# A change to a kernel

A Trainium2 kernel in raw Bass. Each change is traced through the code before it is run; then its result is given, and at the end why.

## The kernel

This version passes the check below. Parts that the changes do not touch are left out, as marked.

~~~python
import concourse.bass as bass
from concourse import mybir
from contextlib import ExitStack
B, T, D, H, DH = 16, 64, 128, 16, 8
TOK = B * T
G = 4
GB = B // G
GT = GB * T
NJ = GT // 128
SP_ = H // 2
TERMS = 6
Q_PART = (0, 0, 0, 1, 1, 2)
K_PART = (0, 1, 2, 0, 1, 0)
# ... lines 14 to 16 left out
STRIDE = 4
K16 = T // STRIDE
# ... lines 19 to 25 left out
CST = 397
# ... lines 27 to 37 left out
ATT = ["sa", "ca", "l1", "l2", "l3"]
# ... lines 39 to 41 left out
STACK = {"sa": 0, "l1": 1, "l2": 0, "l3": 1}
# ... lines 43 to 45 left out
WC_OF = {"sa": 0, "ca": 1, "l1_upd": 2, "l1_res": 3, "f": 4, "l1": 8}
# ... lines 47 to 49 left out
X_IN = {"sa": "x0", "ca": "x1", "f": "x2", "l1": "x3", "l2": "x4", "g": "x5", "l3": "x6"}
X_OUT = {"sa": "x1", "ca": "x2", "f": "x3", "l1": "x4", "l2": "x5"}
OWN = {"q": ["q_parts"], "m": ["m_row"], "av": ["divide"], "flip": ["attT"], "z": ["scale"], "flip_x": ["ln"],
       "h": ["gelu"], "y": ["x6"], "ms": ["floor"], "out": ["fin"]}
TURNS = {"s": ["max"], "k": ["k_parts"], "v": ["v_even", "v_odd"], "ctx_rows": ["ctx_normed"],
         "weights": ["weights_kept"]}
def timetable():
    jobs, tail = {}, {}
    def add(engine, cost, step, name="", g=0, i=0, after=()):
        jobs[step, name, g, i] = (engine, cost, [k if len(k) == 4 else k + (0,) * (4 - len(k)) for k in after])
        return (step, name, g, i)
    groups = range(G)
    for n, (name, t) in enumerate((("x", 3), ("w1", 4), ("cols", 5), ("consts", 6), ("ctx", 8), ("w2", 12), ("w3", 16),
                                   ("rest", 18))):
        add(f"load{n}", t, "load", name)
    def load(name):
        return ("load", name, 0, 0)
    w0 = add("pe", 2.6, "weights", i=0, after=[load("w2")])
    w0k = add("dve", .6, "weights_kept", i=0, after=[w0])
    w1 = add("pe", 2.0, "weights", i=1, after=[load("w3")])
    add("dve", .6, "weights_kept", i=1, after=[w1])
    w2 = add("pe", .8, "weights", i=2, after=[w0k, load("w3")])
# ... lines 72 to 83 stand in the diff
    add("sp", .7, "k_rows", i=1, after=[zs[-1]])
    add("dve", .9, "key_mask", after=[load("rest")])
    add("sp", 1.3, "km_stack", after=[("key_mask", ""), zs[-1]])
    band = add("dve", 3.3, "band", after=[load("rest")])
    add("dve", 1., "gammas", after=[load("w3")])
    cms = add("act", 2., "ctx_ms", after=[load("rest")])
    crs = add("pool", .4, "ctx_rs", after=[cms])
# ... lines 91 to 112 stand in the diff
                after += [("ctx_normed", "", g)]
            if name == "ca":
                after += [rep]
            v = add("pe", .9, "v", name, g, after=after + v_free + [("v_base", "", 0, V_BASE[name])])
# ... lines 117 to 123 stand in the diff
    for g in groups:
        k = add("pe", .45, "ctx_rows", "", g, after=[ctx_scaled, ("v", "l2", g), ("k", "l2", g)])
        add("act", .3, "ctx_normed", "", g, after=[k])
    keys_of("l3", [("t", "l1", g, GB - 1) for g in groups], [("av", "l1", g, GB - 1) for g in groups])
    for g in groups:
        k = load("x")
        def attention(name, k):
            k = add("pe", .45, "q", name, g, after=[k, load("w2" if name != "sa" else "w1")])
            q_parts = k = add("act", .75, "q_parts", name, g, after=[k])
            k = add("dve", .35, "q_rest", name, g, after=[k])
# ... lines 134 to 140 stand in the diff
            if name == "l3":
                stacked.append(band)
                sq = add("act", .35, "x_sq", name, g, after=[("x6", "g", g)])
                ms = add("pe", .2, "ms", name, g, after=[sq, q_parts])
                floored = [add("dve", .2, "floor", name, g, after=[ms])]
            else:
                floored, maxes = [], []
                for i in range(S_UNITS[name]):
                    s = add("pe", 1.7 if name == "ca" else .7, "s", name, g, i, after=stacked)
                    maxes.append(add("dve", .65, "max", name, g, i, after=[s]))
                k = add("dve", .3, "max_parts", name, g, after=maxes)
                k = add("pe", .2, "m", name, g, after=[k])
                k = add("act", .2, "m_row", name, g, after=[k])
                stacked = [add("sp", .7, "m_stack", name, g, after=[k])] + ([k_rows[name]] if name in k_rows else [])
# ... lines 155 to 161 stand in the diff
                               + ([("v_odd", name, g)] if name != "ca" else []) + (avs[-1:] or floored)))
            k = add("dve", .6, "divide", name, g, after=avs)
            k = add("pe", .45, "flip", name, g, after=[k])
            return add("act", .3, "attT", name, g, after=[k])
        def norm(name, k):
            k = add("pe", 2.6 if name == "f" else 1.3, "z", name, g, after=[k, ("weights_kept", "", 0, 3)])
            k = add("act", .4, "var", name, g, after=[k])
# ... lines 169 to 175 stand in the diff
                k = add("act", .8, "gelu", name, g, i, after=[h] + (
                    [("k_low", "l2", gg) for gg in groups] + [("ctx_normed", "", gg) for gg in groups]
                    + [("kc_rows", ""), ("k_rows", "", 0, 1)] if name == "f" else [("k_low", "l3", g)]))
            return k
        k = norm("sa", attention("sa", k))
        k = norm("ca", attention("ca", k))
        k = norm("f", hidden("f", k))
        k = norm("l1", attention("l1", k))
        k = norm("l2", attention("l2", k))
# ... lines 185 to 187 left out
        k = attention("l3", k)
# ... lines 189 to 192 left out
    for k, (_, _, after) in jobs.items():
        for x in after:
            users.setdefault(x, []).append(k)
    def way(k):
# ... lines 197 to 203 stand in the diff
        best = None
        for k in ready:
            step, name, g, i = k
            engine, cost, after = jobs[k]
            need = list(after)
            if step in TURNS and len(turns) >= 2:
                need += [(r,) + turns[-2][1:] for r in TURNS[turns[-2][0]] if (r,) + turns[-2][1:] in jobs]
            if step == "t" and len(ts) >= 2:
                need.append(("exp",) + ts[-2][1:])
            if step == ("square" if name == "l3" else "exp"):
                u = ts.index(("t",) + k[1:])
                if u >= P_SLOTS:
                    need.append(("av",) + ts[u - P_SLOTS][1:])
            if step == "exp":
                same = [x for x in ts if x[1] == "l3"]
                u = same.index(("t",) + k[1:]) if name == "l3" else 0
                if u >= 2:
                    need.append(("square",) + same[u - 2][1:])
# ... lines 222 to 233 stand in the diff
        ready.remove(k)
        ready |= {u for u in users.get(k, []) if u in waiting and all(x in end for x in jobs[u][2])}
        if k[0] in TURNS:
            turns.append(k)
# ... lines 238 to 244 stand in the diff
for k_ in ORDER:
    SEEN[k_[0]] = NTH[k_] = SEEN.get(k_[0], 0) + 1
TURN = [k_ for k_ in ORDER if k_[0] in TURNS]
T_ORDER = [k_ for k_ in ORDER if k_[0] == "t"]
L3_ORDER = [k_ for k_ in T_ORDER if k_[1] == "l3"]
def nth(step, name="", g=0, i=0):
    return NTH[step, name, g, i]
def nth_all(step, name=""):
    return max(n for k, n in NTH.items() if k[:2] == (step, name))
def nth_of_layer(step, name, g, i=0):
# ... lines 255 to 257 left out
def own_before(step, name, g, i=0):
    mine = [k for k in ORDER if k[0] in OWN and k[2] == g and not (k[0] == "av" and k[3])]
    n = mine.index((step, name, g, i))
# ... lines 261 to 264 left out
def turn(step, name, g, i=0):
    n = TURN.index((step, name, g, i))
    return n % 2, (readers(TURN[n - 2]) if n >= 2 else [])
def build(nc, a, out):
    F, BF = mybir.dt.float32, mybir.dt.bfloat16
    ALU, ACT, AX = mybir.AluOpType, mybir.ActivationFunctionType, mybir.AxisListType
    ctx = ExitStack()
    with ctx:
        def sb(name, shape, dt=F):
            return ctx.enter_context(nc.sbuf_tensor(f"{name}_sb", shape, dt))
        sems = {}
        def sem(name):
            if name not in sems:
                sems[name] = ctx.enter_context(nc.semaphore(name))
            return sems[name]
        W = sb("W", [128, len(MATS), 128])
        V = sb("V", [128, len(COLS)])
        def mat(n):
            return W[:, MATS.index(n), :]
        def col(n):
            return V[:, COLS.index(n):COLS.index(n) + 1]
        x_buf = [sb("xa", [128, TOK]), sb("xb", [128, TOK])]
        ctxT = sb("ctxT", [128, TOK])
        hid = sb("hid", [128, F_CHUNKS, TOK])
        k_full = hid[:, 0, :].rearrange("p (g n) -> p g n", g=G)
        k_rest = hid[:, 1, :].rearrange("p (g n) -> p g n", g=G)
        k_ones = hid[0:4, 2, :].bitcast(BF).rearrange("p (e n) -> p e n", e=2)
        cn = hid[:, 3, :].rearrange("p (n d) -> p n d", d=128)
# ... lines 293 to 298 stand in the diff
        fin = q_full
        q_stack = sb("q_stack", [128, G, SP_, GT], BF)
        k_stack = [sb(f"k_stack{i}", [128, SP_, 2, TOK], BF) for i in range(2)]
        kc_stack = sb("kc_stack", [128, SP_, 2, K16 * B], BF)
        ctx_rep = (k_stack[1][:, :, :, :].rearrange("p s e n -> p (s e n)").bitcast(F)[:, 0:4 * TOK]
# ... lines 304 to 309 stand in the diff
        m_col = sb("m_col", [128, G, NJ, SP_, 2])
        m_part = sb("m_part", [128, G, NJ, 2, 2, SP_], BF)
        m_row = sb("m_row", [32, G, GT], BF)
        rden = sb("rden", [128, G, NJ, H])
        var = sb("var", [128, G, NJ])
        vare = sb("vare", [128, G, NJ])
        rstd = sb("rstd", [128, G, NJ])
        half = sb("half", [128, 8])
        WC = sb("WC", [128, 9, 128])
        rows = sb("rows", [1, 5, 128])
        ones_row = sb("ones_row", [1, 128])
        ones_col = sb("ones_col", [128, 1])
        identb = sb("identb", [128, 128], BF)
        cst = sb("cst", [128, CST])
        two_i = sb("two_i", [64, 128], BF)
        causal = sb("causal", [64, 2, 64], BF)
        e_mask = cst[:, CST - 8:CST]
        q_ones = sb("q_ones", [2, GT], BF)
        km_u8 = sb("km_u8", [1, TOK], mybir.dt.uint8)
        km = sb("km", [1, TOK], BF)
        band = sb("band", [64, TOK], BF)
        cms = sb("cms", [128, B // 2])
        cmse = sb("cmse", [128, B // 2])
        crs = sb("crs", [128, B // 2])
        floor = sb("floor", [128, G, NJ])
        bank = [ctx.enter_context(nc.psum_tensor(f"bank{g}", [128, 512], F)) for g in range(G)]
        s_bank = [ctx.enter_context(nc.psum_tensor(f"s_bank{i}", [128, 512], F)) for i in range(2)]
        t_bank = [ctx.enter_context(nc.psum_tensor(f"t_bank{i}", [128, 512], F)) for i in range(2)]
        def X(x):
            return x_buf[X_OF[x]]
        def tok(g):
            return slice(g * GT, (g + 1) * GT)
# ... lines 342 to 355 stand in the diff
        @block.sync
        def _(sp):
            sp.dma_start(x_buf[0][:], a["xT"]).then_inc(sem("x_loaded"), 16)
            sp.dma_start(W[:, 0:FIRST_MATS, :], a["mats"][:, 0:FIRST_MATS, :]).then_inc(sem("w1_loaded"), 16)
            sp.dma_start(V[:], a["cols"]).then_inc(sem("v_loaded"), 16)
            sp.dma_start(cst[:], a["consts"]).then_inc(sem("cst_loaded"), 16)
            sp.dma_start(ctxT[:], a["ctxT"]).then_inc(sem("ctx_loaded"), 16)
            sp.dma_start(W[:, FIRST_MATS:NEXT_MATS, :], a["mats"][:, FIRST_MATS:NEXT_MATS, :]
                         ).then_inc(sem("w2_loaded"), 16)
            sp.dma_start(W[:, NEXT_MATS:, :], a["mats"][:, NEXT_MATS:, :]).then_inc(sem("w3_loaded"), 16)
            sp.dma_start(cn, a["ctx"].rearrange("(n p) d -> p n d", p=128)).then_inc(sem("cn_loaded"), 16)
# ... lines 367 to 402 stand in the diff
                sp.dma_start(k_stack[i][R_MASK:R_ALL, :, :, :].rearrange("r s e n -> r s (e n)"),
                             k_ones.rearrange("r e n -> r (e n)").unsqueeze(1).to_broadcast([4, SP_, 2 * TOK])
                             ).then_inc(sem(f"k_rows{i}"), 16)
            def kc_rows():
                sp.wait_ge(sem("kc_zero"), nth("kc_zero"))
                sp.wait_ge(sem("const_ready"), 5)
                for e in range(2):
                    sp.dma_start(kc_stack[R_MASK:R_ALL, :, e, :],
                                 k_ones[:, e, 0:B * K16].unsqueeze(1).to_broadcast([4, SP_, B * K16])
                                 ).then_inc(sem("kc_rows"), 16)
            def km_stack():
                sp.wait_ge(sem("key_mask"), nth("key_mask"))
                sp.wait_ge(sem("k_zero"), nth_all("k_zero"))
                for e in range(2):
                    sp.dma_start(k_stack[1][R_TERMS + e:R_TERMS + e + 1, :, e, :],
                                 km[:].unsqueeze(1).to_broadcast([1, SP_, TOK])).then_inc(sem("l1_k_stacked"), 16)
            def q_to_stack(name, g):
                sp.wait_ge(sem("q_low"), nth("q_low", name, g))
                if name != "sa":
                    before = ATT[ATT.index(name) - 1]
                    sp.wait_ge(sem("t"), nth("t", before, g, T_UNITS[before] - 1))
                for t in range(TERMS):
# ... lines 425 to 446 left out
        def _(pe):
# ... lines 448 to 456 left out
            def mm(o, l, r, start=True, stop=True):
                return pe.matmul(o, l, r, start=start, stop=stop)
            def x_ready(name, g):
                x = X_IN[name]
                if x == "x0":
                    pe.wait_ge(sem("x_loaded"), 16)
                elif x == "x6":
                    pe.wait_ge(sem("x6"), nth("x6", "g", g))
                else:
                    pe.wait_ge(sem("ln"), nth("ln", X_FROM[x], g))
            def weights(i):
                o = take_turn("weights", "", 0, i)
                if i == 0:
                    pe.wait_ge(sem("w1_loaded"), 16)
                    pe.wait_ge(sem("w2_loaded"), 16)
# ... lines 472 to 474 left out
                    last = mm(o[:, 384:512], mat("ident"), mat("center"), start=False)
                elif i == 1:
                    pe.wait_ge(sem("w3_loaded"), 16)
                    for c in range(F_CHUNKS):
                        last = mm(o[:, c * 128:(c + 1) * 128], mat(f"f_w2_{c}"), mat("center"))
                elif i == 2:
                    pe.wait_ge(sem("weights_kept"), nth("weights_kept", i=0))
                    pe.wait_ge(sem("v_loaded"), 16)
                    mm(o[:, 0:128], mat("l1_outT"), WC[:, WC_OF["l1_upd"], :])
                    last = mm(o[0:1, 128:256], col("l2_vb"), mat("center"))
                else:
                    pe.wait_ge(sem("weights_kept"), nth("weights_kept", i=2))
                    for name, terms in (("sa", [("sa_vb", WC[:, 0, :]), ("sa_ob", mat("center"))]),
                                        ("ca", [("ca_vb", WC[:, 1, :]), ("ca_ob", mat("center"))]),
                                        ("f", [("f_b2", mat("center"))]),
                                        ("l1", [("l1_tb", WC[:, 8, :]), ("l1_ob", WC[:, WC_OF["l1_upd"], :]),
                                                ("l1_ub", mat("center"))])):
                        c = ROW_OF[name] * 128
                        for n, (b, m) in enumerate(terms):
                            last = mm(o[0:1, c:c + 128], col(b), m, start=n == 0, stop=n == len(terms) - 1)
                last.then_inc(sem("weights"), 1)
            def keys_of(name, g):
# ... lines 497 to 502 stand in the diff
                mm(o[:, 0:GT], mat(f"{name}_k"), (x_buf[0] if name == "sa" else ctxT)[:, tok(g)]
                   ).then_inc(sem("k"), 1)
            def values(name, g):
                o = take_turn("v", name, g)
                src = x_buf[0] if name == "sa" else ctxT
                pe.wait_ge(sem("w1_loaded" if name == "sa" else "w2_loaded"), 16)
                pe.wait_ge(sem("x_loaded" if name == "sa" else "ctx_loaded"), 16)
                if name == "l3":
                    pe.wait_ge(sem("ctx_normed"), nth("ctx_normed", g=g))
                    pe.wait_ge(sem("gammas"), 1)
                for i in range(GB):
                    b = g * GB + i
                    for e in range(2):
                        w = mat(f"{name}_v").rearrange("p (s e n) -> p s e n", e=2, n=DH)[:, :, e, :]
                        last = mm(o[64 * e:64 * e + 64, i * 64:(i + 1) * 64].rearrange("p (s n) -> p s n", n=DH),
                                  src[:, b * T:(b + 1) * T], w)
                last.then_inc(sem("v"), 1)
            def values_ca(g):
                o = take_turn("v", "ca", g)
                pe.wait_ge(sem("w2_loaded"), 16)
                pe.wait_ge(sem("ctx_rep"), 1)
                for i in range(GB):
# ... lines 525 to 531 left out
            def scores(name, g, i):
                o = take_turn("s", name, g, i)
                if i == 0:
                    pe.wait_ge(sem(f"q_stacked{g}"), 16 * TERMS * (ATT.index(name) + 1))
# ... lines 536 to 549 left out
                if name == "l2":
                    pe.wait_ge(sem("const_ready"), 5)
# ... lines 552 to 563 left out
            def max_rows(name, g):
                o = take("m", name, g)[0:32, 0:GT // 2].bitcast(BF)
                pe.wait_ge(sem("max_parts"), nth("max_parts", name, g))
                pe.wait_ge(sem("const_ready"), 5)
# ... lines 568 to 571 left out
            def scores_t(name, g, i):
                u = T_ORDER.index(("t", name, g, i))
                if i == 0:
                    if name == "l3":
                        pe.wait_ge(sem(f"q_stacked{g}"), 16 * TERMS * (ATT.index(name) + 1))
                        stacked_k(pe, name)
                        pe.wait_ge(sem("band"), 1)
                    else:
                        pe.wait_ge(sem(f"m_stacked{g}"), 16 * (ATT.index(name) + 1))
                        pe.wait_ge(sem("q_ones_stacked"), 16)
                        if name == "ca":
                            pe.wait_ge(sem("kc_rows"), 32)
                        else:
                            pe.wait_ge(sem(f"k_rows{STACK[name]}"), 16)
                if u >= 2:
                    pe.wait_ge(sem("exp"), nth(*("exp",) + T_ORDER[u - 2][1:]))
# ... lines 588 to 609 left out
            def attend(name, g, i):
# ... lines 611 to 619 left out
                else:
                    pe.wait_ge(sem("exp"), nth("exp", name, g, i))
# ... lines 622 to 643 left out
            def centred(name, g):
                bank_ = take("z", name, g)
                if name == "f":
                    pe.wait_ge(sem("gelu"), nth("gelu", "f", g, 1))
                else:
                    pe.wait_ge(sem("attT"), nth("attT", name, g))
                pe.wait_ge(sem("weights_kept"), nth_all("weights_kept"))
                res = WC[:, WC_OF["l1_res"], :] if name == "l1" else mat("center")
# ... lines 652 to 663 left out
            def hidden(name, g, i):
                x_ready(name, g)
                o = take("h", name, g, i)
                for c in range(2):
                    last = mm(o[:, c * GT:(c + 1) * GT], mat(f"{name}_w1_{2 * i + c}"), X(X_IN[name])[:, tok(g)])
                last.then_inc(sem("h"), 1)
            for step, name, g, i in ORDER:
                if step == "weights":
                    weights(i)
                elif step == "k":
                    keys_of(name, g)
                elif step == "v" and name == "ca":
# ... lines 676 to 678 left out
                elif step == "ctx_rows":
                    o = take_turn("ctx_rows", "", g)
                    pe.wait_ge(sem("ctx_scale"), 1)
                    for j in range(NJ):
                        last = pe.transpose(o[:, j * 128:(j + 1) * 128], cn[:, g * NJ + j, :], mat("ident"))
                    last.then_inc(sem("ctx_rows"), 1)
                elif step == "q":
                    x_ready(name, g)
                    if name == "l3":
                        pe.wait_ge(sem("gammas"), 1)
                    o = take("q", name, g)
                    mm(o[:, 0:GT], mat(f"{name}_q"), X(X_IN[name])[:, tok(g)]).then_inc(sem("q"), 1)
                elif step == "s":
                    scores(name, g, i)
# ... lines 693 to 706 left out
                elif step == "y":
                    o = take("y", "g", g)
                    pe.wait_ge(sem("gelu"), nth("gelu", "g", g, 1))
# ... lines 710 to 713 left out
                elif step == "ms":
                    o = take("ms", name, g)
                    pe.wait_ge(sem("x_sq"), nth("x_sq", name, g))
                    for j in range(NJ):
                        last = mm(o[:, j:j + 1], k_full[:, g, j * 128:(j + 1) * 128], ones_col[:, :])
                    last.then_inc(sem("ms"), 1)
                elif step == "out":
                    o = take("out", "", g)
                    pe.wait_ge(sem("attT"), nth("attT", "l3", g))
                    for j in range(NJ):
                        oj = o[:, j * 128:(j + 1) * 128]
                        mm(oj, X("x6")[:, g * GT + j * 128:g * GT + (j + 1) * 128], mat("ident"), stop=False)
                        last = mm(oj, attT[:, g, j * 128:(j + 1) * 128], mat("l3_o"), start=False)
                    last.then_inc(sem("out"), 1)
        @block.scalar
        def _(act):
            def parts(name, side, g):
                act.wait_ge(sem(side), nth(side, name, g))
                if side == "q":
                    dst, src = q_full[:, g, :], bank[g][:, 0:GT]
                    if name != "sa":
# ... lines 735 to 741 stand in the diff
                    if name == "l3":
                        act.wait_ge(sem("z"), nth("z", "f", g))
                if name == "l3":
                    act.activation(dst, src, ACT.Copy)
                    act.activation(*paired(name, side, 0, g, src), ACT.Copy).then_inc(sem(f"{side}_parts"), 1)
# ... lines 747 to 749 left out
                act.activation(*paired(name, side, 0, g, src), ACT.Identity, bias=bias, scale=1.0
                               ).then_inc(sem(f"{side}_parts"), 1)
            def value_half(name, g):
                act.wait_ge(sem("v"), nth("v", name, g))
                act.wait_ge(sem("v_base"), nth("v_base", i=V_BASE[name]))
                if name in V_BEFORE:
                    act.wait_ge(sem("av"), nth_all("av", V_BEFORE[name]))
                src = s_bank[turn("v", name, g)[0]][64:128, 0:256].rearrange("p (c d) -> p c d", d=DH)
                dst = v_ext[VALUES[name]][64:128, g * GB:(g + 1) * GB, :, :, :].rearrange("p b s e n -> p (b s) e n")
                act.activation(dst[:, :, 1, 0:DH], src, ACT.Copy).then_inc(sem("v_odd"), 1)
            def exps(name, g, i):
                u = T_ORDER.index(("t", name, g, i))
                act.wait_ge(sem("t"), nth("t", name, g, i))
                if name == "l3":
                    n = L3_ORDER.index(("t", name, g, i))
                    if n >= 2:
                        act.wait_ge(sem("square"), nth(*("square",) + L3_ORDER[n - 2][1:]))
                    act.activation(relu[:, n % 2, :], t_bank[u % 2][:, :], ACT.Relu).then_inc(sem("exp"), 1)
                    return
                if u >= P_SLOTS:
# ... lines 770 to 775 stand in the diff
            for step, name, g, i in ORDER:
                if step == "k_parts":
                    parts(name, "k", g)
                elif step == "q_parts":
                    parts(name, "q", g)
                elif step == "v_odd":
                    value_half(name, g)
# ... lines 783 to 789 stand in the diff
                    act.wait_ge(sem("ctx_rows"), nth("ctx_rows", g=g))
                    act.activation(ctxT[:, tok(g)], s_bank[turn("ctx_rows", "", g)[0]][:, 0:GT], ACT.Copy
                                   ).then_inc(sem("ctx_normed"), 1)
                elif step == "m_row":
                    act.wait_ge(sem("m"), nth("m", name, g))
                    if name != "sa":
                        act.wait_ge(sem(f"m_stacked{g}"), 16 * ATT.index(name))
                    act.activation(m_row[:, g, :], bank[g][0:32, 0:GT // 2].bitcast(BF), ACT.Copy
                                   ).then_inc(sem("m_row"), 1)
                elif step == "exp":
# ... lines 800 to 803 left out
                elif step == "var":
                    act.wait_ge(sem("z"), nth("z", name, g))
                    for j in range(NJ):
                        last = act.activation(att[:, g, j, :], bank[g][:, j * 128:(j + 1) * 128], ACT.Square,
                                              scale=D ** -0.5, accum_out=var[:, g, j:j + 1])
                    last.then_inc(sem("var"), 1)
# ... lines 810 to 816 stand in the diff
                    act.wait_ge(sem("h"), nth("h", name, g, i))
                    if name == "f" and i == 0:
                        act.wait_ge(sem("k_low"), nth_all("k_low", "l2"))
                        act.wait_ge(sem("ctx_rows"), nth_all("ctx_rows"))
                        act.wait_ge(sem("kc_rows"), 32)
                        act.wait_ge(sem("k_rows1"), 16)
                    elif i == 0:
                        act.wait_ge(sem("k_low"), nth("k_low", "l3", g))
# ... lines 825 to 828 left out
                    last.then_inc(sem("gelu"), 1)
                elif step == "x_sq":
                    act.wait_ge(sem("x6"), nth("x6", "g", g))
                    act.activation(k_full[:, g, :], X("x6")[:, tok(g)], ACT.Square, scale=D ** -0.5
# ... lines 833 to 837 left out
        def _(dve):
# ... lines 839 to 849 left out
            def value_half(name, g):
# ... lines 851 to 860 left out
                if name in V_BEFORE:
                    dve.wait_ge(sem("av"), nth_all("av", V_BEFORE[name]))
# ... lines 863 to 870 left out
            def band_mask():
                dve.wait_ge(sem("idx_loaded"), 16)
                dve.tensor_scalar(dist, idx, cst[0:64, 386:387], None, ALU.subtract).then_inc(sem("distance"), 1)
# ... lines 874 to 876 left out
                dve.tensor_scalar(band[:], dist, 1.0, -BIG, ALU.is_gt, ALU.mult).then_inc(sem("band"), 1)
# ... lines 878 to 892 left out
            def divide(name, g):
# ... lines 894 to 897 left out
                if name == "l3":
                    dve.wait_ge(sem("floor"), nth("floor", name, g))
                    dve.tensor_tensor(rden[:, g, :, :], den.rearrange("p (j h) -> p j h", j=NJ),
                                      floor[:, g, :].unsqueeze(2).to_broadcast([128, NJ, H]),
                                      ALU.max).then_inc(sem("den_floored"), 1)
                    dve.wait_ge(sem("den_floored"), nth_of_layer("divide", name, g))
                    den = rd
                dve.reciprocal(rd, den).then_inc(sem("rden"), 1)
                dve.wait_ge(sem("rden"), nth("divide", name, g))
# ... lines 907 to 926 stand in the diff
                    key_mask()
                elif step == "band":
                    band_mask()
                elif step == "gammas":
                    dve.wait_ge(sem("w3_loaded"), 16)
                    dve.wait_ge(sem("v_loaded"), 16)
                    for n, c in (("l3_q", "l3_gq"), ("l3_k", "l3_gk"), ("l3_v", "l3_gk")):
                        last = dve.tensor_scalar(mat(n), mat(n), col(c), None, ALU.mult)
                    last.then_inc(sem("gammas"), 1)
                elif step == "ctx_scale":
                    dve.wait_ge(sem("ctx_rs"), 1)
                    dve.tensor_tensor(cn, cn, crs[:].unsqueeze(2).to_broadcast([128, B // 2, 128]), ALU.mult
                                      ).then_inc(sem("ctx_scale"), 1)
                elif step == "q_rest":
                    dve.wait_ge(sem("q_parts"), nth("q_parts", name, g))
                    dve.tensor_tensor(q_rest[:, g, :], q_full[:, g, :], q_part[:, 0, g, :], ALU.subtract
# ... lines 943 to 969 left out
                elif step == "square":
                    u = T_ORDER.index(("t", name, g, i))
                    n = L3_ORDER.index(("t", name, g, i))
                    dve.wait_ge(sem("exp"), nth("exp", name, g, i))
                    dve.wait_ge(sem("av"), nth(*("av",) + T_ORDER[u - P_SLOTS][1:]))
                    dve.tensor_tensor(probs[:, u % P_SLOTS, :], relu[:, n % 2, :], relu[:, n % 2, :], ALU.mult
                                      ).then_inc(sem("square"), 1)
        @block.gpsimd
        def _(pool):
            def v_base(i):
                n = B * SP_
                which = 0 if i == 0 else 1
                pool.wait_ge(sem("cst_loaded"), 16)
                if i == 1:
                    flat = v_ext[1][:, :, :, :, :].rearrange("p b s e n -> p (b s e) n")
                    pool.tensor_copy(flat[:, :, DH].rearrange("p (c a) -> p c a", a=8),
                                     e_mask.unsqueeze(1).to_broadcast([128, 2 * B, 8])).then_inc(sem("v_base"), 1)
                    return
                if i == 2:
                    pool.wait_ge(sem("av"), nth_all("av", "ca"))
                pool.memset(v_ext[which][:], 0.0).then_inc(sem("v_zero"), 1)
                pool.wait_ge(sem("v_zero"), 1 if i == 0 else 2)
# ... lines 992 to 997 stand in the diff
                    v_base(i)
                elif step == "ctx_rep":
                    pool.wait_ge(sem("ctx_loaded"), 16)
                    for pi in range(2):
                        for e in range(2):
                            last = pool.tensor_copy(
                                ctx_rep[:, :, pi, :, e, :],
                                ctxT[:].rearrange("p (b k r) -> p b k r", b=B, r=STRIDE)[:, :, :, 2 * pi + e]
                                .unsqueeze(2).to_broadcast([128, B, 4, K16]))
                    last.then_inc(sem("ctx_rep"), 1)
                elif step == "kc_zero":
                    pool.memset(kc_stack[:].bitcast(F), 0.0).then_inc(sem("kc_zero"), 1)
                elif step == "k_zero":
                    if i == 0:
                        pool.wait_ge(sem("v"), nth_all("v", "ca"))
                    pool.memset(k_stack[1][:, 2 * i:2 * i + 2, :, :].bitcast(F), 0.0).then_inc(sem("k_zero"), 1)
                elif step == "ctx_rs":
                    pool.wait_ge(sem("half_ready"), 1)
                    pool.wait_ge(sem("ctx_ms"), 1)
                    pool.tensor_scalar(cmse[:], cms[:], EPS_RMS, None, ALU.add).then_inc(sem("ctx_ms_eps"), 1)
                    pool.wait_ge(sem("ctx_ms_eps"), 1)
                    pool.tensor_tensor(crs[:], cmse[:], half[:], ALU.pow).then_inc(sem("ctx_rs"), 1)
                elif step == "k_rest":
                    pool.wait_ge(sem("k_parts"), nth("k_parts", name, g))
                    part, x = paired(name, "k", 0, g, k_full[:, g, :])
                    pool.tensor_tensor(paired(name, "k", 0, g, k_rest[:, g, :])[1], x, part, ALU.subtract
                                       ).then_inc(sem("k_rest"), 1)
                elif step == "k_mid":
                    pool.wait_ge(sem("k_rest"), nth("k_rest", name, g))
                    pool.tensor_copy(*paired(name, "k", 1, g, k_rest[:, g, :])).then_inc(sem("k_mid"), 1)
                elif step == "k_low":
                    pool.wait_ge(sem("k_mid"), nth("k_mid", name, g))
                    part, x = paired(name, "k", 1, g, k_rest[:, g, :])
                    pool.tensor_tensor(paired(name, "k", 2, g, k_rest[:, g, :])[0], x, part, ALU.subtract
                                       ).then_inc(sem("k_low"), 1)
# ... lines 1033 to 1039 left out
def constants():
# ... lines 1041 to 1121 left out
~~~

## The check

Each version is built for the chip and then run in the instruction-level simulator with its race detector on. The run must end, and the outputs must be finite and agree with the reference within bounds. A version can fail by a data race, a semaphore race, a deadlock, NaN or inf, wrong values, a read of memory that it has not written, or a refusal by the build. The simulator fills memory that was never written with NaN and refuses most reads of bytes that still belong to an earlier tile.

## Change 1, to the kernel above

~~~diff
--- before.py
+++ after.py
@@ -72,12 +72,15 @@
     w2k = add("dve", .3, "weights_kept", i=2, after=[w2])
     w3 = add("pe", 1.8, "weights", i=3, after=[w2k])
     add("dve", .6, "weights_kept", i=3, after=[w3])
+    z0 = [add("dve", 4.4, "k_zero_first", i=0), add("pool", 4.4, "k_zero_first", i=1)]
+    constants_ready = add("dve", 1.6, "constants", after=[load("consts")])
+    ck = add("dve", .5, "ca_k_split", after=[load("w2")])
     add("pool", 2.4, "v_base", i=0, after=[load("consts")])
     add("pool", .6, "v_base", i=1, after=[load("consts")])
     rep = add("pool", 5., "ctx_rep", after=[load("ctx"), ("v_base", "", 0, 1)])
     kcz = add("pool", 3., "kc_zero", after=[rep])
-    add("sp", 1.3, "kc_rows", after=[kcz])
-    add("sp", .7, "k_rows", i=0, after=[load("consts")])
+    add("sp", 1.3, "kc_rows", after=[kcz, constants_ready])
+    add("sp", 1.3, "k_rows", i=0, after=[constants_ready] + z0)
     zs = []
     for i in range(4):
         zs.append(add("pool", 2.2, "k_zero", i=i, after=[("v_even", "ca", g) for g in groups] + zs[-1:]))
@@ -91,22 +94,34 @@
     ctx_scaled = add("dve", 1.2, "ctx_scale", after=[crs])
     add("pool", 2.8, "v_base", i=2, after=[("av", "ca", g) for g in groups])
     def keys_of(name, k_free, v_free):
-        prev = ATT[ATT.index(name) - 1] if name != "sa" else None
+        prev = {"l1": "sa", "l2": "l1", "l3": "l2"}.get(name)
         lows = []
-        for g in groups:
+        low = "k0_low" if name == "sa" else "k_low"
+        if name == "ca":
+            k = add("pe", .45, "k", name, after=[load("ctx"), ck, ("k0_low", "sa", 0)])
+            for e, cost, step in (("act", .75, "k_parts"), ("pool", .4, "k_rest"), ("pool", .4, "k_mid"),
+                                  ("pool", .4, "k_low")):
+                k = add(e, cost, step, name, after=[k])
+            lows = [k]
+        for g in groups if name != "ca" else ():
             after = [load("w1"), load("x")] if name == "sa" else [load("w2"), load("ctx")]
             if name != "sa":
-                after += [("k_stack", prev, 0, TERMS - 1), ("k_low", prev, g)]
+                after += [("k_stack", prev, 0, t) for t in range(TERMS)]
+                after += [("k_low", "ca", 0) if name == "l1" else ("k_low", prev, g)]
             if name == "l3":
                 after += [("ctx_normed", "", g), ("z", "f", g), ("gammas", "")]
             k = add("pe", .45, "k", name, g, after=after)
             k = add("act", .75, "k_parts", name, g, after=[k])
+            if name == "sa":
+                k = add("dve", .35, "k0_rest", name, g, after=[k] + z0[:1])
+                k = add("dve", .35, "k0_mid", name, g, after=[k])
+                lows.append(add("dve", .35, "k0_low", name, g, after=[k]))
+                continue
             k = add("pool", .6, "k_rest", name, g, after=[k])
             k = add("pool", .6, "k_mid", name, g, after=[k])
             lows.append(add("pool", .6, "k_low", name, g, after=[k]))
         for t in range(TERMS):
-            add("sp", 2.6 if name == "ca" else 1.3, "k_stack", name, 0, t, after=lows + k_free
-                + ([("k_stack", name, 0, t - 1)] if t else []))
+            add("sp", 1.3, "k_stack", name, 0, t, after=lows + k_free)
         for g in groups:
             after = [load("w1"), load("x")] if name == "sa" else [load("w2"), load("ctx")]
             if name == "l3":
@@ -117,7 +132,7 @@
             add("dve", .35, "v_even", name, g, after=[v])
             if name != "ca":
                 add("act", .35, "v_odd", name, g, after=[v])
-    keys_of("sa", [], [])
+    keys_of("sa", z0, [])
     keys_of("ca", [kcz], [])
     keys_of("l1", [zs[-1]], [("av", "sa", g, GB - 1) for g in groups])
     keys_of("l2", [("t", "sa", g, GB - 1) for g in groups], [("av", "ca", g) for g in groups])
@@ -134,7 +149,7 @@
             k = add("dve", .35, "q_mid", name, g, after=[k])
             k = add("dve", .35, "q_low", name, g, after=[k])
             k = add("sp", 4., "q_stack", name, g, after=[k])
-            stacked = [k, ("k_stack", name, 0, TERMS - 1)]
+            stacked = [k] + [("k_stack", name, 0, t) for t in range(TERMS)]
             k_rows = {"sa": ("k_rows", "", 0, 0), "l1": ("k_rows", "", 0, 1), "ca": ("kc_rows", "")}
             if name == "l1":
                 stacked.append(("km_stack", ""))
@@ -155,7 +170,7 @@
             avs = []
             for i in range(T_UNITS[name]):
                 t = add("pe", {"ca": 1.7, "l2": .7, "l3": .7}.get(name, .45), "t", name, g, i, after=stacked)
-                p = add("act", .5, "exp", name, g, i, after=[t])
+                p = add("act", .5, "exp", name, g, i, after=[t] + ([band, cms] if name == "sa" else []))
                 if name == "l3":
                     p = add("dve", .6, "square", name, g, i, after=[p])
                 avs.append(add("pe", .9, "av", name, g, i, after=[p, ("v_even", name, g)]
@@ -169,7 +184,7 @@
             k = add("pool", .4, "rstd", name, g, after=[k])
             k = add("dve", .35, "scale", name, g, after=[k])
             k = add("pe", .45, "flip_x", name, g, after=[k])
-            return add("act", .5, "ln", name, g, after=[k])
+            return add("act", .5, "ln", name, g, after=[k] + ([("k", "ca", 0)] if name == "sa" else []))
         def hidden(name, k):
             for i in range(2):
                 h = add("pe", .9, "h", name, g, i, after=[k])
@@ -197,7 +212,7 @@
         if k not in tail:
             tail[k] = jobs[k][1] + HOP + max([way(u) for u in users.get(k, [])], default=0)
         return tail[k]
-    end, free, order, turns, ts = {}, {}, [], [], []
+    end, free, order, turns, ts, table = {}, {}, [], [], [], "exp"
     waiting = set(jobs)
     ready = {k for k in waiting if not jobs[k][2]}
     while waiting:
@@ -222,12 +237,17 @@
             if any(x not in end for x in need):
                 continue
             start = max([free.get(engine, 0)] + [end[x] for x in need])
+            kind = {"exp": "relu" if name == "l3" else "exp", "gelu": "gelu"}.get(step)
+            if kind in ("exp", "gelu") and kind != table:
+                start += TABLE_LOAD
             rank = (start, -(way(k) - LEAD * g), k)
             if best is None or rank < best[0]:
                 best = (rank, k)
         (start, _, _), k = best
         engine, cost, _ = jobs[k]
         free[engine] = start + cost
+        if k[0] == "gelu" or k[0] == "exp" and k[1] != "l3":
+            table = k[0]
         end[k] = start + cost + (DMA_HOP if engine == "sp" else HOP)
         order.append(k)
         waiting.remove(k)
@@ -238,7 +258,7 @@
         if k[0] == "t":
             ts.append(k)
     return order
-HOP, DMA_HOP, LEAD = .2, 2., 10.
+HOP, DMA_HOP, LEAD, TABLE_LOAD = .2, 2., 10., 1.3
 ORDER = timetable()
 SEEN = {}
 NTH = {}
@@ -293,6 +313,7 @@
         q_full = sb("q_full", [128, G, GT])
         q_rest = sb("q_rest", [128, G, GT])
         q_part = sb("q_part", [128, 3, G, GT], BF)
+        kc_part = sb("kc_part", [128, 3, B * K16], BF)
         k_part = sb("k_part", [128, 3, TOK], BF)
         attT = q_full
         att = q_rest[:, :, :].rearrange("p g (j d) -> p g j d", j=NJ)
@@ -304,6 +325,8 @@
                    .rearrange("p (b c a e k) -> p b c a e k", b=B, c=2, a=4, e=2))
         v_ext = [sb(f"v_ext{i}", [128, B, SP_, 2, DH + 1]) for i in range(2)]
         probs = sb("probs", [128, P_SLOTS, SP_ * T])
+        ctx_sq = probs[:, 2:4, :].rearrange("p a n -> p (a n)")
+        ca_k_split = x_buf[1][:, 0:STRIDE * 128].rearrange("p (r n) -> p r n", r=STRIDE)
         relu = sb("relu", [128, 2, SP_ * T])
         idx = relu[0:64, :, :].bitcast(mybir.dt.int32).rearrange("p a n -> p (a n)")
         dist = probs[0:64, 0:2, :].rearrange("p a n -> p (a n)")
@@ -342,14 +365,13 @@
         def keys(stack, rows_, s, b):
             return stack[0:rows_, s, :, :].rearrange("p e n -> p (e n)").rearrange("p (x b) -> p x b", b=B)[:, :, b]
         def stacked_k(eng, name):
-            n = TERMS * (4 if name == "ca" else 2) + (2 if name == "l1" else 0)
+            n = TERMS * 2 + (2 if name == "l1" else 0)
             eng.wait_ge(sem(f"{name}_k_stacked"), 16 * n)
         def paired(name, side, t, g, x):
             if side == "q":
                 return q_part[:, t, g, :], x
             if name == "ca":
-                return (k_part[:, t, :].rearrange("p (r k b) -> p b k r", r=STRIDE, b=B)[:, g * GB:(g + 1) * GB],
-                        x.rearrange("p (b k r) -> p b k r", b=GB, r=STRIDE))
+                return kc_part[:, t, :], x
             return (k_part[:, t, :].rearrange("p (k b) -> p b k", b=B)[:, g * GB:(g + 1) * GB],
                     x.rearrange("p (b k) -> p b k", b=GB))
         block = ctx.enter_context(nc.Block())
@@ -367,36 +389,29 @@
             sp.dma_start(idx, a["idx"].to_broadcast([64, TOK])).then_inc(sem("idx_loaded"), 16)
             sp.dma_start(km_u8[:], a["key_mask"]).then_inc(sem("km_loaded"), 16)
             def k_stack_term(name, t):
-                if t == 0:
-                    sp.wait_ge(sem("k_low"), nth_all("k_low", name))
+                low = "k0_low" if name == "sa" else "k_low"
+                sp.wait_ge(sem(low), nth_all(low, name))
                 if name == "ca":
-                    if t == 0:
-                        sp.wait_ge(sem("kc_zero"), nth("kc_zero"))
-                    for e in range(2):
-                        for pi in range(2):
-                            r, res = 16 * t + 8 * e, 2 * pi + e
-                            sp.dma_start(kc_stack[r:r + 8, pi::2, e, :],
-                                         k_part[64 * e + pi:64 * e + 64:2, K_PART[t], 256 * res:256 * res + 256]
-                                         ).then_inc(sem("ca_k_stacked"), 16)
-                    return
-                ks = k_stack[STACK[name]]
-                if t == 0:
-                    if STACK[name]:
-                        sp.wait_ge(sem("k_zero"), nth_all("k_zero"))
-                    else:
-                        sp.wait_ge(sem("k_zero_first"), 1)
-                    if name in ("l2", "l3"):
-                        sp.wait_ge(sem("t"), nth_all("t", {"l2": "sa", "l3": "l1"}[name]))
+                    ks, part = kc_stack, kc_part
+                    sp.wait_ge(sem("kc_zero"), nth("kc_zero"))
+                elif STACK[name]:
+                    ks, part = k_stack[1], k_part
+                    sp.wait_ge(sem("k_zero"), nth_all("k_zero"))
+                else:
+                    ks, part = k_stack[0], k_part
+                    sp.wait_ge(sem("k_zero_first"), 2)
+                if name in ("l2", "l3"):
+                    sp.wait_ge(sem("t"), nth_all("t", {"l2": "sa", "l3": "l1"}[name]))
                 for e in range(2):
                     r = 16 * t + 8 * e
-                    sp.dma_start(ks[r:r + 8, :, e, :], k_part[64 * e:64 * e + 64, K_PART[t], :]
+                    sp.dma_start(ks[r:r + 8, :, e, :], part[64 * e:64 * e + 64, K_PART[t], :]
                                  ).then_inc(sem(f"{name}_k_stacked"), 16)
             def k_rows(i):
                 sp.wait_ge(sem("const_ready"), 5)
                 if i:
                     sp.wait_ge(sem("k_zero"), nth_all("k_zero"))
                 else:
-                    sp.wait_ge(sem("k_zero_first"), 1)
+                    sp.wait_ge(sem("k_zero_first"), 2)
                     sp.dma_start(q_stack[R_TERMS:R_MASK, :, :, :].rearrange("r g s n -> r (g s) n"),
                                  q_ones[:].unsqueeze(1).to_broadcast([2, G * SP_, GT])
                                  ).then_inc(sem("q_ones_stacked"), 16)
@@ -497,6 +512,14 @@
                 o = take_turn("k", name, g)
                 pe.wait_ge(sem("w1_loaded" if name == "sa" else "w2_loaded"), 16)
                 pe.wait_ge(sem("x_loaded" if name == "sa" else "ctx_loaded"), 16)
+                if name == "ca":
+                    pe.wait_ge(sem("ca_k_split"), 1)
+                    for r in range(STRIDE):
+                        last = mm(o[:, 0:B * K16].rearrange("p (k b) -> p k b", b=B), ca_k_split[:, r, :],
+                                  ctxT[:].rearrange("p (b k r) -> p k b r", b=B, r=STRIDE)[:, :, :, r],
+                                  start=r == 0, stop=r == STRIDE - 1)
+                    last.then_inc(sem("k"), 1)
+                    return
                 if name == "l3":
                     pe.wait_ge(sem("ctx_normed"), nth("ctx_normed", g=g))
                     pe.wait_ge(sem("gammas"), 1)
@@ -735,7 +758,12 @@
                         act.wait_ge(sem(f"q_stacked{g}"), 16 * TERMS * ATT.index(name))
                 else:
                     dst, src = k_full[:, g, :], s_bank[turn("k", name, g)[0]][:, 0:GT]
-                    if name != "sa":
+                    if name == "ca":
+                        act.wait_ge(sem("k0_low"), nth("k0_low", "sa", g))
+                    elif name == "l1":
+                        stacked_k(act, "sa")
+                        act.wait_ge(sem("k_low"), nth("k_low", "ca"))
+                    elif name != "sa":
                         before = ATT[ATT.index(name) - 1]
                         stacked_k(act, before)
                         act.wait_ge(sem("k_low"), nth("k_low", before, g))
@@ -770,6 +798,7 @@
                     act.wait_ge(sem("av"), nth(*("av",) + T_ORDER[u - P_SLOTS][1:]))
                 else:
                     act.wait_ge(sem("band"), 1)
+                    act.wait_ge(sem("ctx_ms"), 1)
                 act.activation(probs[:, u % P_SLOTS, :], t_bank[u % 2][:, :], ACT.Exp, scale=SCALE
                                ).then_inc(sem("exp"), 1)
             act.wait_ge(sem("v_loaded"), 16)
@@ -783,7 +812,7 @@
                 elif step == "ctx_ms":
                     act.wait_ge(sem("cn_loaded"), 16)
                     for n in range(B // 2):
-                        last = act.activation(x_buf[1][:, n * 128:(n + 1) * 128], cn[:, n, :], ACT.Square,
+                        last = act.activation(ctx_sq[:, n * 128:(n + 1) * 128], cn[:, n, :], ACT.Square,
                                               scale=D ** -0.5, accum_out=cms[:, n:n + 1])
                     last.then_inc(sem("ctx_ms"), 1)
                 elif step == "ctx_normed":
@@ -810,7 +839,7 @@
                 elif step == "ln":
                     act.wait_ge(sem("flip_x"), nth("flip_x", name, g))
                     if name == "sa":
-                        act.wait_ge(sem("ctx_ms"), 1)
+                        act.wait_ge(sem("k"), nth("k", "ca"))
                     act.activation(X(X_OUT[name])[:, tok(g)], bank[g][:, 0:GT], ACT.Identity,
                                    bias=col(f"{name}_lb"), scale=col(f"{name}_lg")).then_inc(sem("ln"), 1)
                 elif step == "gelu":
@@ -907,20 +936,45 @@
                 dve.tensor_tensor(att[:, g, :, :].rearrange("p j (h n) -> p (j h) n", n=DH), src[:, :, 0:DH],
                                   rd.unsqueeze(2).to_broadcast([128, NJ * H, DH]), ALU.mult
                                   ).then_inc(sem("divide"), 1)
-            dve.memset(k_stack[0][:].bitcast(F), 0.0).then_inc(sem("k_zero_first"), 1)
+            dve.memset(k_stack[0][:, 0:4, :, :].bitcast(F), 0.0).then_inc(sem("k_zero_first"), 1)
             dve.memset(ones_row[:], 1.0)
             dve.memset(ones_col[:], 1.0)
             dve.memset(q_ones[:], 1.0).then_inc(sem("const_ready"), 1)
-            dve.wait_ge(sem("cst_loaded"), 16)
-            dve.tensor_copy(identb[:], cst[:, 0:128]).then_inc(sem("const_ready"), 1)
-            dve.tensor_copy(two_i[:], cst[0:64, 128:256]).then_inc(sem("const_ready"), 1)
-            dve.tensor_copy(causal[:], cst[0:64, 256:384].rearrange("p (a k) -> p a k", a=2)
-                            ).then_inc(sem("const_ready"), 1)
-            dve.tensor_copy(k_ones, cst[0:4, 384:386].unsqueeze(2).to_broadcast([4, 2, TOK])
-                            ).then_inc(sem("const_ready"), 1)
             for step, name, g, i in ORDER:
                 if step == "weights_kept":
                     weights_kept(i)
+                elif step == "constants":
+                    dve.wait_ge(sem("cst_loaded"), 16)
+                    dve.tensor_copy(identb[:], cst[:, 0:128]).then_inc(sem("const_ready"), 1)
+                    dve.tensor_copy(two_i[:], cst[0:64, 128:256]).then_inc(sem("const_ready"), 1)
+                    dve.tensor_copy(causal[:], cst[0:64, 256:384].rearrange("p (a k) -> p a k", a=2)
+                                    ).then_inc(sem("const_ready"), 1)
+                    dve.tensor_copy(k_ones, cst[0:4, 384:386].unsqueeze(2).to_broadcast([4, 2, TOK])
+                                    ).then_inc(sem("const_ready"), 1)
+                elif step == "ca_k_split":
+                    dve.memset(ca_k_split[:], 0.0).then_inc(sem("ca_k_zero"), 1)
+                    dve.wait_ge(sem("ca_k_zero"), 1)
+                    dve.wait_ge(sem("w2_loaded"), 16)
+                    for r in range(STRIDE):
+                        pi, e = r // 2, r % 2
+                        of_e = slice(64 * e, 64 * e + 64)
+                        last = dve.tensor_copy(
+                            ca_k_split[:, r, of_e].rearrange("p (a c) -> p a c", c=2)[:, :, pi],
+                            mat("ca_k")[:, of_e].rearrange("p (a c) -> p a c", c=2)[:, :, pi])
+                    last.then_inc(sem("ca_k_split"), 1)
+                elif step == "k0_rest":
+                    dve.wait_ge(sem("k_parts"), nth("k_parts", name, g))
+                    part, x = paired(name, "k", 0, g, k_full[:, g, :])
+                    dve.tensor_tensor(paired(name, "k", 0, g, k_rest[:, g, :])[1], x, part, ALU.subtract
+                                      ).then_inc(sem("k0_rest"), 1)
+                elif step == "k0_mid":
+                    dve.wait_ge(sem("k0_rest"), nth("k0_rest", name, g))
+                    dve.tensor_copy(*paired(name, "k", 1, g, k_rest[:, g, :])).then_inc(sem("k0_mid"), 1)
+                elif step == "k0_low":
+                    dve.wait_ge(sem("k0_mid"), nth("k0_mid", name, g))
+                    part, x = paired(name, "k", 1, g, k_rest[:, g, :])
+                    dve.tensor_tensor(paired(name, "k", 2, g, k_rest[:, g, :])[0], x, part, ALU.subtract
+                                      ).then_inc(sem("k0_low"), 1)
                 elif step == "v_even":
                     value_half(name, g)
                 elif step == "key_mask":
@@ -992,6 +1046,7 @@
                 ve = v_ext[which][:, :, :, :, :].rearrange("p b s e n -> p (b s) e n")
                 pool.tensor_copy(ve[:, :, :, DH], cst[:, 387:389].unsqueeze(1).to_broadcast([128, n, 2])
                                  ).then_inc(sem("v_base"), 1)
+            pool.memset(k_stack[0][:, 4:8, :, :].bitcast(F), 0.0).then_inc(sem("k_zero_first"), 1)
             pool.memset(half[:], -0.5).then_inc(sem("half_ready"), 1)
             for step, name, g, i in ORDER:
                 if step == "v_base":
~~~

### Trace

1. The hunks, in order.
- Timetable: `k_zero_first` jobs on two engines, `constants` and `ca_k_split` jobs, new dependencies for `kc_rows` and `k_rows`.
- `keys_of`: one `ca` job at g=0, sa splitting on DVE as `k0_rest/k0_mid/k0_low`, stack terms unchained, `z0` passed for sa.
- `attention`: waits for all terms. sa `exp` follows `band, cms`, and sa `ln` follows k of ca.
- Scheduler: activation-table cost added.
- Buffers: new `kc_part`; `ctx_sq` on probs slots 2:4; `ca_k_split` on `x_buf[1][:, 0:512]`.
- `stacked_k` and `paired` changed for ca.
- SP: `k_stack_term` re-waits for every term, and `k_zero_first` is awaited to 2.
- PE: four accumulating matmuls for ca.
- ACT: waits in `parts`, `exps` and `ln`; squares go to `ctx_sq`.
- DVE: half memset, constants moved into ORDER, split and k0 steps. Pool: the other half memset.

2. Does the folded ca projection give the old values? `ca_k_split[:, r, of_e]` receives, at `[:, :, pi]`, columns 64e+2a+pi, with pi=r//2 and e=r%2. For r=0 these are even columns 0..62; for r=1, even columns 64..126; for r=2, odd columns 1..63; for r=3, odd columns 65..127. Each output row m thus takes exactly one residue, 2*(m%2)+m//64. The removed DMA took partition 64e+pi+2j at block res=2*pi+e and put it at row j//4, s=pi+2*(j%4). That partition is 64e+8*row+s. The new DMA maps partition 64e+8*row+s to `[row, s]`, and s%2 is m%2. Columns were (k b) within a residue; the matmul output is `"p (k b) -> p k b"`. They agree.

3. Shapes and accumulation. `o[:, 0:B * K16]` is 256 fp32, inside one bank. The moving slice is [128,16,16] and the stationary one [128,128]. The r=0 matmul has start=True and writes all 256 columns on all partitions, so r=1..3 add, as the Trainium skill's PSUM page describes for first_mm. Zero columns add finite zeros because ctxT is loaded. `kc_part[:, t, :]` is [128,256], matching a GT=256 source. It holds 3*256*2 = 1536 bytes per partition; MATS and P_SLOTS are left out, so no space total can be formed.

4. Who fills `ca_k_split`? The memset increments `ca_k_zero`, DVE waits for 1 and for `w2_loaded` 16, then issues four disjoint copies, the last incrementing `ca_k_split`. PE waits for 1. The next writer of these bytes would be sa `ln` in x1; `act.wait_ge(sem("k"), nth("k", "ca"))` stands before it, after the last matmul. ctx_ms formerly wrote here, and now goes to `ctx_sq`, so no early ACT write meets the memset.

5. Does `ctx_sq` collide in probs? It needs eight 128-wide pieces, 1024 values, two slots of 512. P_SLOTS is in unseen lines. Slots 0:2 hold `dist`, disjoint from 2:4. For u below P_SLOTS, `exps` waits for `band` 1 and `ctx_ms` 1. Can a non-sa exp come first without ctx_ms ahead of it in ACT order? ca in a group needs sa's norm, hence sa's avs and exps, each behind `band, cms`. ctx_ms therefore precedes it in ORDER.

6. k_full and k_rest reuse. sa g: ACT writes k_full[g], DVE `k0_rest` reads it and writes k_rest[g], mid and low follow with waits on each. ca writes k_full[0] only, after `k0_low` of sa g=0. Pool `k_rest` of ca follows k_parts, so DVE's last read of k_rest[0] is behind it. For l1, ACT waits for `stacked_k(act, "sa")`, 192, which comes after all four `k0_low` and all 12 DMAs reading k_part, plus `k_low` of ca for group 0. Groups 1..3 were not touched by ca. l2 and l3 use their predecessor as before. kc_part is used by one layer only.

7. Stack DMA counts. sa, ca, l2 and l3 issue 6*2 = 12 DMAs, 192; l1 adds two from km_stack, 224. `stacked_k` gives TERMS*2 (+2), awaiting the full total, which is the only safe count by the Trainium skill's DMA page. The destination for term t=5, e=1 is rows 88..95, disjoint from the others, so unchained issue does no harm. The source waits are repeated for each term: `low`, zeroing, and t of sa or l1 for l2 and l3.

8. `k_zero_first` is incremented once by DVE (s 0:4) and once by Pool (s 4:8). Its SP waiters need 2, so neither increment alone can satisfy them. The halves cover all eight s values. PE reads stack 0 only after the stack DMAs.

9. The constants moved into ORDER: can a PE wait for `const_ready` 5 block DVE before it reaches them? Consts arrive at 6.2 in the timetable. The sa path to scores needs k, the DVE splits, stack terms of 1.3 each on SP, and a 4.0 q_stack, so s lies well past 10. `constants` competes on DVE from 6.2 with a long tail through k_rows. It precedes sa's max. The t step additionally depends on k_rows, hence on constants. kc_rows depends on them too. The unseen scores lines may wait for 5, and this order still serves them.

10. Other cycles. k of ca depends on load ctx, ck and k0_low sa 0; none needs sa's ln. ln sa depends on k ca in the timetable. ACT k_parts l1 waits for sa terms, which k l1 has as dependencies. l2's k_parts waits for km_stack through 224, while the timetable lists only l1's terms. Could km_stack sit behind an SP job that needs k of l2? km_stack becomes ready with the final zeroing, so any SP gap admits it. k_stack l2 or q_stack l1 come only after several hops past l1's terms. An unbroken run of displacing jobs through that stretch is improbable, and the timetable cannot be computed exactly with lines left out.

11. ctxT is rewritten by `ctx_normed`. The ca key matmuls read all its tokens. ctx_rows g follows k l2 g, then k_low l1, then k_low ca, hence k ca on the PE queue earlier; `ctx_normed` waits on `ctx_rows`. Ordered. The s_bank used by k of ca goes through `take_turn`, with its reader k_parts still registered at g=0.

12. Operand rules: the new DVE copies and subtractions start at partition 0 in SBUF, and Pool touches no PSUM. References such as `("k_low", "ca", 0)` pad to existing jobs, and no printed line names a ca key step with g above 0. The scheduler's table cost only shifts order.

13. Weighing: no fault follows from the printed lines. The riskiest access is the reuse of x_buf[1] for the split weights, closed by `act.wait_ge(sem("k"), nth("k", "ca"))` before sa `ln`; next is ctx_sq in probs, closed by `act.wait_ge(sem("ctx_ms"), 1)`. Residual doubt lies in unseen sizes and the computed order. The forecast is a pass.

Verdict before the run: it passes the check (chance of passing: 83 in 100).

### Result

The version failed with a data race.

~~~text
RaceCondition: Single-core race (core 0)
READ(W_sb) without proper synchronization with prior op WRITE(W_sb) that updates w1_loaded to 16, but this READ only waited on w1_loaded >= 0. The prior op is SDMA packets on HWDGE queue of SP (qSPDynamicHW) engines 0,1,2,3,4,5,6,7,8,9,10,11,12,13,14,15 (#1 on engine 0).
Prior Instruction I-53 :  SP DMACopy out=[dt.float32@W_sb_set:[[4992, 128], [1, 640]]] in=[dt.float32@in_mats_set:[[4992, 128], [1, 640]]] queue=qSPDynamicHW mode=Copy oob_is_err=True cce_op=AluOpType.bypass single_packet=False ant_dge_precooked=True  update:S[w1_loaded]+=16
Current Instruction I-409 :  PE Matmult wait:S[x_loaded]>=16 out=[dt.float32@bank0_set:[[512, 128], [1, 256]]] in=[dt.float32@xa_sb_set:[[1024, 128], [1, 256]], dt.float32@W_sb_set+256:[[4992, 128], [1, 128]]] start_tensor_calc=True stop_tensor_calc=True tile_size=(128, 128) tile_position=(0, 0)  update:S[q]++1
~~~

## Trying a fix

I-409 is the `q` matmul on PE: it writes `bank0`, reads `xa`, and reads `W` from offset 256, which I-53 loads with `w1_loaded` += 16. For sa, `x_ready` waits only for `x_loaded`; the `q` branch names no weight load, although its timetable job depends on `w1`. The old order was safe if `keys_of`, `values` or `weights` had already awaited `w1_loaded` on PE. The new jobs and dependencies in `keys_of` change the ranks, so `q` likely now precedes them all. The repair must put the load wait in `q` itself, correct under any order. `band_mask` names no load of `cst` either: it awaits only `idx_loaded` before it reads `cst`, since the change moved DVE's opening `cst_loaded` wait into a job.

~~~diff
--- before.py
+++ after.py
@@ -710,4 +710,5 @@
                     if name == "l3":
                         pe.wait_ge(sem("gammas"), 1)
+                    pe.wait_ge(sem("w1_loaded" if name == "sa" else "w2_loaded"), 16)
                     o = take("q", name, g)
                     mm(o[:, 0:GT], mat(f"{name}_q"), X(X_IN[name])[:, tok(g)]).then_inc(sem("q"), 1)
@@ -899,4 +900,5 @@
                                   ).then_inc(sem("key_mask"), 1)
             def band_mask():
+                dve.wait_ge(sem("cst_loaded"), 16)
                 dve.wait_ge(sem("idx_loaded"), 16)
                 dve.tensor_scalar(dist, idx, cst[0:64, 386:387], None, ALU.subtract).then_inc(sem("distance"), 1)
~~~

Each `q` now waits for its weight load's full 16, matching the timetable, so I-409 cannot read `W` before I-53 lands. `band_mask` likewise names the load of `cst`. Both loads are issued by SP before any stack job and depend on no engine, so the waits add no cycle and change no count or space. The remaining risk is another wait that the old order implied, in a left-out line such as the sa scores, or a second fault hidden behind this one. Chance of passing: 77 in 100.

The patched version passed the check.

The run confirms the `w1_loaded` wait in `q`, a cure; the patched version was not run on a chip. The non-sa `w2_loaded` wait repeats what sa's `z` ensures through `weights_kept`, and nothing of the change is given up. In the timetable `constants` is ready at 6.2 and `band` at 18.2, so DVE likely still waits for `cst_loaded` before `band_mask` without the `band_mask` hunk. "The repair must put the load wait in `q` itself" is too strong: the `x0` branch of `x_ready` could hold it. "Both loads" are three.

## Why change 1 failed

The deciding rule, from the Trainium skill's DMA page, is that only a full completion count shows landed data; `x_loaded` says nothing of another DMA. Before the change, k of sa likely led on PE and its own weight wait covered q. Up to the scores, k's path fell from 13.0 to 4.75, below q's 7.45, so q leads the tie. A chip could therefore multiply by stale weights (not run).

The trace in hindsight. No step visited the q branch on PE. Step 12 dismissed a change of order with "The scheduler's table cost only shifts order", as if every instruction carried its own waits, whatever order ORDER gives. Step 7 was right that "unchained issue does no harm" to the stack DMAs themselves, but it did not ask how the shorter k path moves PE work. Timetable edges such as `after=[k, load("w2" if name != "sa" else "w1")]` fix only the order of the list; they emit no semaphore wait.

The printed q step showed no weight wait, and `x_ready` showed only `x_loaded` for x0, so step 13 was wrong that "no fault follows from the printed lines". Comparing the k and q paths up to the scores, before and after the change, would have pointed to the swap. Step 9 followed the sa path, but asked only whether `const_ready` could block DVE, not which PE instruction comes first.

To carry over. When a change alters costs or dependencies in a computed issue order, check for each reader of data that a DMA or another engine writes that its own step waits on that write, or that a step which must precede it in every possible order does. A wait merely inherited from an earlier instruction on the queue can move behind the reader.
